# A change to a kernel

A Trainium2 kernel in Tile. Each change is traced through the code before it is run; then its result is given, and at the end why.

## The inputs

From the reference program:

~~~python
kernel_name = 'mk_metaformer_d4_conv_nchw128_50a030'
~~~

The reference program's inputs, by name, type and shape:

~~~text
x: float32 [4, 128, 64, 64]
L0_conv_w_reduce: float32 [32, 128]
L0_conv_b_reduce: float32 [32]
L0_conv_w_span: float32 [392, 32]
L0_conv_b_span: float32 [392]
L0_ffn_W: float32 [128, 128]
L0_ffn_V: float32 [128, 128]
L0_ffn_gamma: float32 [128]
L0_ffn_beta: float32 [128]
L1_conv_w_off: float32 [18, 128, 3, 3]
L1_conv_b_off: float32 [18]
L1_conv_w_mod: float32 [9, 128, 3, 3]
L1_conv_b_mod: float32 [9]
L1_conv_weight: float32 [128, 128, 3, 3]
L1_conv_bias: float32 [128]
L1_ffn_gate_w: float32 [64, 128]
L1_ffn_gate_b: float32 [64]
L1_ffn_weight1: float32 [64, 129, 512]
L1_ffn_weight2: float32 [64, 513, 128]
L2_conv_reweight: float32 [124, 128, 3, 3]
L2_conv_conv_w: float32 [4, 128, 3, 3]
L2_ffn_gate_w: float32 [64, 128]
L2_ffn_gate_b: float32 [64]
L2_ffn_weight1: float32 [64, 129, 512]
L2_ffn_weight2: float32 [64, 513, 128]
L3_conv_w_qkv: float32 [384, 128]
L3_conv_w_out: float32 [128, 128]
L3_conv_b_out: float32 [128]
L3_ffn_router_w: float32 [128, 8]
L3_ffn_router_b: float32 [8]
L3_ffn_expert_w: float32 [8, 128, 128]
L3_ffn_expert_b: float32 [8, 128]
~~~

## The kernel

This version passes the check below. Parts that the changes do not touch are left out, as marked.

~~~python
from contextlib import ExitStack
from functools import partial
import concourse.bass as bass
import concourse.tile as tile
from concourse import mybir
from concourse.masks import make_identity
from concourse._compat import with_exitstack
F32 = mybir.dt.float32
BF16 = mybir.dt.bfloat16
I32 = mybir.dt.int32
U32 = mybir.dt.uint32
AF = mybir.ActivationFunctionType
ALU = mybir.AluOpType
AX = mybir.AxisListType
PSUM = bass.MemoryType.PSUM
ENG = mybir.EngineType
ORDERED = {ENG.PE, ENG.Activation, ENG.DVE, ENG.Pool}
P = 128
B, H, W = 4, 64, 64
N = H * W
CH = 512
NCH = N // CH
ROWS = CH // W
NT = N // P
# ... lines 25 to 28 left out
        self.xs = xs
        self.ident = const.tile([P, P], F32, name="ident")
        make_identity(nc, self.ident)
        self.cent = const.tile([P, P], F32, name="cent")
        nc.vector.tensor_scalar_add(self.cent, self.ident, -1.0 / P)
        self.ewin = const.tile([P, 63], F32, name="ewin")
        nc.vector.memset(self.ewin, 0.0)
        nc.vector.memset(self.ewin[:, 31:32], 1.0 / P)
        self.eps = {}
# ... lines 38 to 41 left out
    def row_of_ones(self, n, j):
        return self.ident[0:n, j : j + 1].to_broadcast([n, P])
    def chunk(self, b, c):
        return self.xs[:, b, c * CH : (c + 1) * CH]
    def layernorm(self, batches, eps, dst, sb, ps, banks=2, deep=1):
        self.centred(batches, eps, dst, sb, ps, banks, deep)()
    def centred(self, batches, eps, dst, sb, ps, banks=2, deep=1):
# ... lines 49 to 51 left out
        pv = ps.tile([P, CH], F32, name="ln_var", tag="pv", bufs=deep)
        squares = []
# ... lines 54 to 72 left out
        nc.scalar.activation(rstd, pv, AF.Sqrt, bias=self.eps[eps])
# ... lines 74 to 91 left out
        pv = bank("pv")
        squares = []
# ... lines 94 to 115 left out
        nc.scalar.activation(rstd, pv, AF.Sqrt, bias=self.eps[eps])
# ... lines 117 to 132 left out
        ds, rstds = {}, {}
# ... lines 134 to 154 left out
        def scale(p, r):
            pbs = []
            for q in range(4):
                rows = slice(32 * q, 32 * q + 32)
                own = 32 * q + r
                pb = bank("pb")
                nc.tensor.matmul(
                    pb, self.ident[rows, own : own + 1].to_broadcast([32, P]), rstds[p][rows], start=True, stop=True
                )
                pbs.append(pb)
            for q, pb in enumerate(pbs):
                j = 4 * r + q
                scaled(n * p + j // NCH, j % NCH, ds.pop((p, j)), pb)
# ... lines 168 to 187 left out
    side = H + 2 * pad
# ... lines 189 to 206 left out
        dram = ctx.enter_context(tc.tile_pool(name="inv_dram", bufs=1, space=bass.MemoryType.DRAM))
# ... lines 208 to 211 left out
        bias = held.tile([P, UNITS, BLOCKS], F32, name="bspan", bufs=1)
# ... lines 213 to 233 left out
        with tc.tile_pool(name="inv_a", bufs=2) as sb, tc.tile_pool(name="inv_a_ps", bufs=2, space=PSUM) as ps:
# ... lines 235 to 254 left out
            def bank(tag="pd"):
                return ps.tile([P, CH], F32, name=f"inv_{tag}", tag=tag, bufs={"pd": 2, "pv": 1, "pb": 4, "pr": 1}[tag])
# ... lines 257 to 286 left out
        sb = ctx.enter_context(tc.tile_pool(name="inv", bufs=2))
        ps = ctx.enter_context(tc.tile_pool(name="inv_ps", bufs=1, space=PSUM))
        wspan = wspan.rearrange("p (i f n m) -> p i f n m", i=K, f=2, n=BLOCKS)
        wtap = [sb.tile([P, K, BLOCKS, 2 * t, 16], F32, name=f"wtap{t}", bufs=1) for t in (4, 3)]
        for half, eng in enumerate((nc.vector, nc.gpsimd)):
# ... lines 292 to 341 left out
        with tc.manual_schedule(engines=ORDERED):
# ... lines 343 to 359 left out
def recurrence(net, beside):
    tc, nc, ins = net.tc, net.nc, net.ins
    LEN, WARM, MOST, BLK = 32, 20, 1.05, 2
    SEGS = N // LEN
    PAIR = B // 2
    PART = CH // LEN
    with ExitStack() as ctx:
        sb = ctx.enter_context(tc.tile_pool(name="rnn", bufs=1))
# ... lines 368 to 383 left out
        scale = sb.tile([P, 1], F32, name="rnn_scale")
        shift = sb.tile([P, 1], F32, name="rnn_shift")
        norm = sb.tile([P, 1], F32, name="rnn_norm")
        beyond = sb.tile([1, 2], F32, name="rnn_beyond")
        flag = sb.tile([1, 1], I32, name="rnn_flag")
# ... lines 389 to 395 left out
        with (
            tc.tile_pool(name="rnn_a", bufs=1) as sa,
            tc.tile_pool(name="rnn_a_ps", bufs=1, space=PSUM) as pa,
            tc.manual_schedule(engines=ORDERED),
        ):
            def bank(tag="pd"):
                return pa.tile([P, CH], F32, name=f"rnn_{tag}", tag=tag, bufs={"pd": 3, "pv": 1, "pb": 4}[tag])
# ... lines 403 to 429 left out
        ps = ctx.enter_context(tc.tile_pool(name="rnn_ps", bufs=2, space=PSUM))
        sums = net.xs.rearrange("p b (s t) -> p t b s", t=LEN)
# ... lines 432 to 461 left out
        def begin():
            return [e[:, :, 0:SEGS] for e in ends]
        with tc.manual_schedule(engines=ORDERED):
# ... lines 465 to 468 left out
        with tc.manual_schedule(engines=ORDERED):
            sweep(0, True, begin())
    return made
class Sampling:
    def __init__(self, net, one, dram):
        tc, nc, ins = net.tc, net.nc, net.ins
        KK = 9
        SIDE = H + 2
# ... lines 477 to 490 left out
        self.bias = one.tile([P, 1], F32, name="dcn_bias")
# ... lines 492 to 513 left out
        dram = ctx.enter_context(net.tc.tile_pool(name="dcn_dram", bufs=1, space=bass.MemoryType.DRAM))
        one = ctx.enter_context(net.tc.tile_pool(name="dcn_early", bufs=1))
        deformable(net, recurrence(net, lambda: Sampling(net, one, dram)))
def deformable(net, sampling):
    tc, nc = net.tc, net.nc
    KK, PAD = 9, 1
    SIDE = H + 2
    NO = 3 * KK
    Q4 = 4
    BANKS = {"pt": 3, "out": 2, "pd": 1, "pv": 1}
    GATHERED = 14
    tables, woff, boff = sampling.tables, sampling.woff, sampling.boff
    wk, bias, grids = sampling.wk, sampling.bias, sampling.grids
    with ExitStack() as ctx:
        one = ctx.enter_context(tc.tile_pool(name="dcn", bufs=1))
        sb = ctx.enter_context(tc.tile_pool(name="dcn_s", bufs=2))
        ps = ctx.enter_context(tc.tile_pool(name="dcn_ps", bufs=2, space=PSUM))
        pads = padded_pair(net, one, PAD, "dcn_pad")
        def new(name, dtype=F32):
# ... lines 533 to 537 left out
            def bank(tag="pd" if b else "pt"):
                return ps.tile([P, CH], F32, name=f"dcn_{tag}", tag=tag, bufs=BANKS[tag])
# ... lines 540 to 737 left out
        parts = ps.tile([P, 2, P], F32, name="dcn_part", bufs=1)
        with tc.manual_schedule(engines=ORDERED):
# ... lines 740 to 744 left out
            def at(lag, do, *args):
                later.setdefault(n + lag, []).append(partial(do, *args))
# ... lines 747 to 780 left out
def expert_choice(net, layer):
    tc, nc, ins = net.tc, net.nc, net.ins
    E, D, HID = 64, P, 512
# ... lines 784 to 789 left out
    EARLY, LATE = 4, 1
    GONE = -3.0e38
    w1, w2 = ins[f"L{layer}_ffn_weight1"], ins[f"L{layer}_ffn_weight2"]
    with ExitStack() as ctx:
        dram = ctx.enter_context(tc.tile_pool(name="moe_dram", bufs=1, space=bass.MemoryType.DRAM))
# ... lines 795 to 808 left out
        FROM = E - EG
# ... lines 810 to 844 left out
            def bank(tag, name):
                return ps.tile([P, CH], F32, name=f"moe_{name}", tag=tag, bufs={"a": 3, "b": 3}.get(tag, 1))
# ... lines 847 to 1021 left out
        with (
            tc.tile_pool(name="moe_b", bufs=2) as sb,
            tc.tile_pool(name="moe_b_ps", bufs=2, space=PSUM) as ps,
            tc.tile_pool(name="moe_w_b", bufs=LATE) as late,
            tc.manual_schedule(engines=ORDERED),
        ):
            def first(g):
# ... lines 1029 to 1051 left out
            def second(g, act, t2):
                po = pos[g % 2]
# ... lines 1054 to 1081 left out
            for g in range(GROUPS + 3):
                if g < GROUPS:
                    hs[g], t2[g] = first(g)
                if 0 <= g - 1 < GROUPS:
                    act[g - 1] = turn(g - 1, hs.pop(g - 1))
                if 0 <= g - 2 < GROUPS:
                    outs[g - 2] = second(g - 2, act.pop(g - 2), t2.pop(g - 2))
                if 0 <= g - 3:
                    hand(g - 3, outs.pop(g - 3))
                for p in range(PAIRS):
                    if g == 1 + 5 * p:
                        nc.scalar.activation(exps, chosen[p], AF.Exp, bias=negs[p])
# ... lines 1094 to 1100 left out
        with tc.tile_pool(name="moe_c_ps", bufs=8, space=PSUM) as ps:
            for p in range(PAIRS):
                for c in range(NCH):
                    for i in range(2):
                        py = ps.tile([P, CH], F32, name="moe_py", tag="py")
                        part = slice(i * E, (i + 1) * E)
                        nc.tensor.matmul(
                            py, ots[p][part], chosen[p][part, c * CH : (c + 1) * CH], start=True, stop=True
                        )
                        xo = net.chunk(2 * p + i, c)
                        nc.vector.tensor_add(xo, xo, py)
def convolution(net):
    tc, nc, ins = net.tc, net.nc, net.ins
    KK, PAD, CLIPPED = 9, 1, 124
    with tc.tile_pool(name="conv", bufs=2) as sb, tc.tile_pool(name="conv_ps", bufs=2, space=PSUM) as ps:
# ... lines 1116 to 1122 left out
        def bank(tag="pd"):
            return ps.tile([P, CH], F32, name=f"conv_{tag}", tag=tag, bufs={"pd": 4, "po": 3, "pv": 1}[tag])
        def clipped(b):
            def inside(c):
                return pads[b % 2][:, PAD + c * ROWS : PAD + (c + 1) * ROWS, PAD : PAD + W]
            for n, _ in enumerate(net.normed(b, 1e-6, inside, sb, bank)):
                if n > NCH:
                    c2 = n - NCH - 1
                    for c in (2 * c2, 2 * c2 + 1):
                        nc.vector.tensor_scalar(inside(c), inside(c), -1.0, 1.0, op0=ALU.max, op1=ALU.min)
                yield
        with tc.manual_schedule(engines=ORDERED):
            for _ in clipped(0):
                pass
            side = iter(())
            for b in range(B):
                for _ in side:
                    pass
                side = clipped(b + 1) if b + 1 < B else iter(())
                for c in range(NCH):
                    po = bank("po")
                    for k in range(KK):
                        i, j = divmod(k, 3)
                        seen = pads[b % 2][:, c * ROWS + i : c * ROWS + i + ROWS, j : j + W]
                        nc.tensor.matmul(as_shape(po, seen), wk[:, k, :], seen, start=k == 0, stop=k == KK - 1)
                        if k % 4 == 3:
                            next(side, None)
                    xo = net.chunk(b, c)
                    nc.vector.tensor_add(xo, xo, po)
def attention(net):
    tc, nc, ins = net.tc, net.nc, net.ins
    HEADS, DH = 4, 32
# ... lines 1155 to 1164 stand in the diff
        bo = one.tile([P, 1], F32, name="att_bo")
        nc.sync.dma_start(bo, ins["L3_conv_b_out"])
        ones_b = one.tile([P, P], BF16, name="att_ones_b")
        nc.vector.memset(ones_b, 1.0)
        ones_f = one.tile([P, DH], F32, name="att_ones_f")
        nc.vector.memset(ones_f, 1.0)
        ident_b = one.tile([P, P], BF16, name="att_ident_b")
        nc.vector.tensor_copy(ident_b, net.ident)
# ... lines 1173 to 1463 stand in the diff
    QUADS = B * NCH // Q4
    with ExitStack() as ctx:
        one = ctx.enter_context(tc.tile_pool(name="top2", bufs=1))
        sb = ctx.enter_context(tc.tile_pool(name="top2_s", bufs=2))
        ps = ctx.enter_context(tc.tile_pool(name="top2_ps", bufs=2, space=PSUM))
        wr = one.tile([P, 32], F32, name="top2_wr")
        nc.sync.dma_start(wr, ins["L3_ffn_router_w"])
        br = one.tile([P, 1, E], F32, name="top2_br")
        nc.sync.dma_start(br[:, 0, :], ins["L3_ffn_router_b"].to_broadcast([P, E]))
        be = one.tile([P, Q4, P], F32, name="top2_be")
        nc.sync.dma_start(be, ins["L3_ffn_expert_b"].rearrange("r (q c) -> r q c", c=P))
        we = one.tile([P, E, P], F32, name="top2_we")
        nc.sync.dma_start(we, ins["L3_ffn_expert_w"].rearrange("e d c -> d e c"))
        number = one.tile([P, 16, E], I32, name="top2_number")
        nc.gpsimd.iota(number, pattern=[[0, 16], [1, E]], base=-E, channel_multiplier=0)
        rank = one.tile([P, 16, E], F32, name="top2_rank")
        nc.vector.tensor_scalar_mul(rank, number, -1.0)
        gates = []
        for i in range(2):
            t = one.tile([P, Q4, P], F32, name=f"top2_gates{i}")
            nc.vector.memset(t, 0.0)
            gates.append(t)
        def bank(tag):
            return ps.tile([P, CH], F32, name=f"top2_{tag}", tag=tag, bufs={"pw": 4}.get(tag, 2))
        def small(name, last=1):
            shape = [P, 16, last] if last > 1 else [P, 16]
            return sb.tile(shape, F32, name=f"top2_{name}", tag=f"top2_{name}")
        def of_token(t):
            return t.unsqueeze(2).to_broadcast([P, 16, E])
        def first_best(lg, name):
            most = small(f"most{name}")
            nc.vector.tensor_reduce(most, lg, AX.X, ALU.max)
            hit = small(f"hit{name}", E)
            nc.vector.tensor_tensor(hit, lg, of_token(most), ALU.is_equal)
            nc.vector.tensor_mul(hit, hit, rank)
            place = small(f"place{name}")
            nc.vector.tensor_reduce(place, hit, AX.X, ALU.max)
            nc.vector.tensor_tensor(hit, rank, of_token(place), ALU.is_equal)
            return most, hit
        def choose(pt, g):
            v = pt.rearrange("p (k q c) -> p k q c", k=Q4, q=Q4)
            rstd = sb.tile([P, Q4, Q4], F32, name="top2_rstd", tag="top2_rstd")
            nc.scalar.activation(rstd, v[:, :, :, E], AF.Sqrt, bias=net.eps[1e-5])
            nc.vector.reciprocal(rstd, rstd)
            lg = small("lg", E)
            lg4 = lg.rearrange("p (k q) e -> p k q e", q=Q4)
            nc.vector.tensor_mul(lg4, v[:, :, :, 0:E], rstd.unsqueeze(3).to_broadcast([P, Q4, Q4, E]))
            nc.vector.tensor_add(lg, lg, br.to_broadcast([P, 16, E]))
# ... lines 1512 to 1514 left out
            nc.vector.scalar_tensor_tensor(
                out=rest, in0=hit0, scalar=-3e38, in1=lg, op0=ALU.mult, op1=ALU.add
# ... lines 1517 to 1520 left out
            nc.scalar.activation(share1, share1, AF.Exp)
            yield
            nc.vector.tensor_scalar_add(share0, share1, 1.0)
            nc.vector.reciprocal(share0, share0)
# ... lines 1525 to 1536 left out
        def prepare(quad):
            b, r = divmod(quad, NCH // Q4)
            d = sb.tile([P, Q4, CH], F32, name="top2_d", tag="top2_d")
            squares = []
            for q in range(Q4):
                pd = bank("pd")
                nc.tensor.matmul(pd, net.cent, net.chunk(b, r * Q4 + q), start=True, stop=True)
                nc.scalar.copy(d[:, q, :], pd)
                sq = sb.tile([P, CH], F32, name="top2_sq", tag="top2_sq", bufs=4)
# ... lines 1546 to 1559 left out
            for k in range(Q4):
                tok = slice(k * P, (k + 1) * P)
# ... lines 1562 to 1572 left out
        def gated(quad, q, i):
            d, gt = made[quad]
            out = []
            for j in range(4):
                rows = slice(32 * j, 32 * j + 32)
                own = 32 * j + 2 * q + i
# ... lines 1579 to 1589 left out
        with tc.manual_schedule(engines=ORDERED):
# ... lines 1591 to 1593 left out
            side = iter(())
            for n, (quad, q, i) in enumerate(halves):
                if q == 0 and i == 0 and quad + 1 < QUADS:
                    side = prepare(quad + 1)
# ... lines 1598 to 1619 left out
def metaformer(ctx, tc, ins, out):
    nc = tc.nc
    const = ctx.enter_context(tc.tile_pool(name="const", bufs=1))
    xs = const.tile([P, B, N], F32, name="xs")
    for b in range(B):
        nc.sync.dma_start(xs[:, b, :], ins["x"][b])
    net = Net(tc, ins, out, const, xs)
# ... lines 1627 to 1660 left out
    bias = np.zeros((4, 4, 4, 2, 4, P), np.float32)
# ... lines 1662 to 1680 left out
~~~

## The check

Each version is built for the chip and then run in the instruction-level simulator with its race detector on. The run must end, and the outputs must be finite and agree with the reference within bounds. A version can fail by a data race, a semaphore race, a deadlock, NaN or inf, wrong values, a read of memory that it has not written, or a refusal by the build. The simulator fills memory that was never written with NaN and refuses most reads of bytes that still belong to an earlier tile. Tile gives a tile its slot at its first write; tiles of one tag take their slots in the order in which the code first writes them, while other ready work may be reordered; a deadlock over slots is found when the kernel is built.

## Change 1, to the kernel above

~~~diff
--- before.py
+++ after.py
@@ -1155,10 +1155,15 @@
     SCALE = DH ** (-0.5)
     QT = CH // P
     NG = B * NCH
-    LEAD = 6
+    LIMIT = 2.0 ** 60
     with ExitStack() as ctx:
         dram = ctx.enter_context(tc.tile_pool(name="att_dram", bufs=1, space=bass.MemoryType.DRAM))
         waiting = [dram.tile([P, N], F32, name=f"att_waiting{b}") for b in range(B)]
+        keys = [dram.tile([P, N], F32, name=f"att_keys{b}") for b in range(B)]
+        kept = dram.tile([B, P, N], F32, name="att_kept")
+        spread = dram.tile([B, NCH, CH], F32, name="att_spread")
+        for b in range(B):
+            nc.sync.dma_start(kept[b], net.xs[:, b, :])
         one = ctx.enter_context(tc.tile_pool(name="att", bufs=1))
         wo = one.tile([P, P], F32, name="att_wo")
         nc.sync.dma_start(wo, ins["L3_conv_w_out"])
@@ -1173,291 +1178,378 @@
         parts = one.tile([P, QT, P], BF16, name="att_parts")
         nc.vector.memset(parts, 0.0)
         cw = one.tile([P, 3 * P], F32, name="att_cw")
+        most = one.tile([P, NG], F32, name="att_most")
+        least = one.tile([P, NG], F32, name="att_least")
+        high = one.tile([32, 2], F32, name="att_high")
+        nc.vector.memset(high, 0.0)
+        flag = one.tile([1, 1], I32, name="att_flag")
         with tc.tile_pool(name="att_w", bufs=1) as wp, tc.tile_pool(name="att_w_ps", bufs=1, space=PSUM) as ps:
             wqkv = wp.tile([P, 3 * P], F32, name="att_wqkv")
             nc.sync.dma_start(wqkv, ins["L3_conv_w_qkv"])
             pw = ps.tile([P, CH], F32, name="att_pw")
             nc.tensor.matmul(pw[:, 0 : 3 * P], net.cent, wqkv, start=True, stop=True)
             nc.vector.tensor_copy(cw, pw[:, 0 : 3 * P])
-        sb = ctx.enter_context(tc.tile_pool(name="att_s", bufs=2))
-        ps = ctx.enter_context(tc.tile_pool(name="att_ps", bufs=1, space=PSUM))
-        def bank(tag, dtype=F32):
-            return ps.tile([P, CH], dtype, name=f"att_{tag}", tag=tag, bufs={"sc": 3}.get(tag, 1))
-        def banks():
-            return ps.tile([P, 2, CH], F32, name="att_mx", tag="mx", bufs=2)
-        def new_query():
-            return sb.tile([P, CH], F32, name="att_q", tag="att_q", bufs=3)
-        def pair():
-            return sb.tile([P, 2, CH], F32, name="att_pair", tag="att_pair", bufs=1)
-        state = {}
-        def project(b):
-            ks = sb.tile([P, N], F32, name="att_k", tag="att_k")
-            scale = sb.tile([P, CH], F32, name="att_scale", tag="att_scale", bufs=1)
-            turned = sb.tile([P, NCH, QT], F32, name="att_turned", tag="att_turned")
-            qs = {}
-            state[b] = (ks, qs, turned)
-            for c in range(0, NCH, 2):
-                pd = banks()
-                for i in range(2):
-                    nc.tensor.matmul(pd[:, i, :], net.cent, net.chunk(b, c + i), start=True, stop=True)
-                sq = pair()
-                nc.scalar.activation(sq, pd, AF.Square)
-                yield
-                pv = banks()[:, 0, :]
-                r = c // 4
-                for i in range(2):
-                    q = (c + i) % 4
-                    nc.tensor.matmul(
-                        pv[32 * q : 32 * q + 32], net.ewin[:, 31 - r : 63 - r], sq[:, i, :], start=True, stop=True
-                    )
-                rows = slice(32 * (c % 4), 32 * (c % 4) + 64)
-                if r == 0:
-                    nc.vector.tensor_copy(scale[rows], pv[rows])
-                else:
-                    nc.vector.tensor_add(scale[rows], scale[rows], pv[rows])
-                yield
-            nc.scalar.activation(scale, scale, AF.Sqrt, bias=net.eps[1e-6])
-            for i in range(QT):
-                part = scale[:, i * P : (i + 1) * P]
-                nc.vector.reciprocal(part, part)
-                yield
-            for c in range(0, NCH, 2):
-                pb = banks()
-                for i in range(2):
-                    rows = slice(32 * ((c + i) % 4), 32 * ((c + i) % 4) + 32)
-                    own = rows.start + c // 4
-                    nc.tensor.matmul(
-                        pb[:, i, :],
-                        net.ident[rows, own : own + 1].to_broadcast([32, P]),
-                        scale[rows],
-                        start=True,
-                        stop=True,
-                    )
-                for i in range(2):
-                    pk = bank("sc")
-                    nc.tensor.matmul(pk, cw[:, P : 2 * P], net.chunk(b, c + i), start=True, stop=True)
-                    k = ks[:, (c + i) * CH : (c + i + 1) * CH]
-                    nc.scalar.copy(k, pk)
-                    nc.vector.tensor_mul(k, k, pb[:, i, :])
-                q = None if b == 0 and c == 0 else pair()
-                for i in range(2):
-                    pq = bank("sc")
-                    nc.tensor.matmul(pq, cw[:, 0:P], net.chunk(b, c + i), start=True, stop=True)
-                    if q is None:
-                        qs[c + i] = new_query()
-                    into = qs[c + i] if q is None else q[:, i, :]
-                    nc.scalar.activation(into, pq, AF.Copy, scale=SCALE)
-                    nc.vector.tensor_mul(into, into, pb[:, i, :])
-                if q is not None:
-                    nc.sync.dma_start(waiting[b][:, c * CH : (c + 2) * CH].rearrange("p (i t) -> p i t", i=2), q)
-                yield
-            pt = banks()[:, 0, :]
-            for k in range(QT):
-                nc.tensor.transpose(pt[:, k * P : (k + 1) * P], scale[:, k * P : (k + 1) * P], net.ident)
-            nc.vector.tensor_copy(
-                turned.rearrange("p (r q) k -> p k q r", q=4),
-                pt.rearrange("p (k q r) -> p k q r", q=4, r=32)[:, :, :, 0 : NCH // 4],
-            )
-            yield
-        def query(b, c):
-            q = new_query()
-            nc.sync.dma_start(q, waiting[b][:, c * CH : (c + 1) * CH])
-            state[b][1][c] = q
-        vals = {}
-        def values(b, c):
-            if c == 0:
-                vals[b] = one.tile([P, NT, P], F32, name="att_vals", tag="att_vals")
-            pv = bank("sc").rearrange("p (t c) -> p t c", c=P)
-            for t in range(QT):
-                tok = slice((QT * c + t) * P, (QT * c + t + 1) * P)
-                nc.tensor.matmul(pv[:, t, :], net.xs[:, b, tok], cw[:, 2 * P : 3 * P], start=True, stop=True)
-            nc.vector.tensor_mul(
-                vals[b][:, QT * c : QT * (c + 1), :],
-                pv,
-                state[b][2][:, c, :].unsqueeze(2).to_broadcast([P, QT, P]),
-            )
-        lows = {}
-        def pass_a(g):
-            b, c = divmod(g, NCH)
-            ks, qs, _ = state[b]
-            q = qs[c]
-            low = sb.tile([P, QT, HEADS], F32, name="att_low", tag="att_low")
-            for t in range(QT):
-                most = sb.tile([P, HEADS, NCH], F32, name="att_most", tag="att_most")
-                for kc in range(NCH):
-                    for half in range(2):
-                        alone = g == 0 and half == 0
-                        pm = [bank("sc") for i in range(2)] if alone else banks()
-                        for i in range(2):
-                            h = 2 * half + i
-                            r = slice(h * DH, (h + 1) * DH)
+        with tc.tile_pool(name="att_s", bufs=2) as sb, tc.tile_pool(name="att_ps", bufs=1, space=PSUM) as ps:
+            ks = sb.tile([P, N], F32, name="att_k", bufs=1)
+            vals = sb.tile([P, NT, P], F32, name="att_vals", bufs=1)
+            def bank(dtype=F32):
+                return ps.tile([P, CH], dtype, name="att_m", tag="m", bufs=1)
+            def pair():
+                return ps.tile([P, 2, CH], F32, name="att_sc", tag="sc", bufs=3)
+            def new_query():
+                return sb.tile([P, CH], F32, name="att_q", tag="att_q", bufs=3)
+            state = {}
+            def project(b, bank):
+                scale = sb.tile([P, CH], F32, name="att_scale", tag="att_scale", bufs=1)
+                turned = sb.tile([P, NCH, QT], F32, name="att_turned", tag="att_turned")
+                qs = {}
+                state[b] = (qs, turned)
+                squares = []
+                for c in range(NCH):
+                    pd = bank()
+                    nc.tensor.matmul(pd, net.cent, net.chunk(b, c), start=True, stop=True)
+                    sq = sb.tile([P, CH], F32, name="att_sq", tag="att_sq", bufs=4)
+                    nc.scalar.activation(sq, pd, AF.Square)
+                    squares.append(sq)
+                    yield
+                    pk = bank()
+                    nc.tensor.matmul(pk, cw[:, P : 2 * P], net.chunk(b, c), start=True, stop=True)
+                    cols = slice(c * CH, (c + 1) * CH)
+                    if b == 0:
+                        nc.vector.tensor_copy(ks[:, cols], pk)
+                    else:
+                        k = sb.tile([P, CH], F32, name="att_kq", tag="att_kq")
+                        nc.vector.tensor_copy(k, pk)
+                        nc.sync.dma_start(keys[b][:, cols], k)
+                    yield
+                    if c % 4 == 3:
+                        pv = bank()
+                        r = c // 4
+                        for q in range(4):
                             nc.tensor.matmul(
-                                pm[i] if alone else pm[:, i, :],
-                                q[r, t * P : (t + 1) * P],
-                                ks[r, kc * CH : (kc + 1) * CH],
+                                pv[32 * q : 32 * q + 32],
+                                net.ewin[:, 31 - r : 63 - r],
+                                squares[4 * r + q],
                                 start=True,
                                 stop=True,
                             )
-                        if alone:
-                            for h in range(2):
-                                nc.vector.tensor_reduce(most[:, h, kc : kc + 1], pm[h], AX.X, ALU.max)
+                        if r == 0:
+                            nc.vector.tensor_copy(scale, pv)
                         else:
-                            nc.vector.tensor_reduce(most[:, 2 * half : 2 * half + 2, kc], pm, AX.X, ALU.max)
-                        if kc == NCH - 1 and half == 1:
-                            nc.vector.tensor_reduce(low[:, t, :], most, AX.X, ALU.max, negate=True)
-                            if t == QT - 1:
-                                finish_a(low, pm[:, 0, 0 : QT * HEADS])
+                            nc.vector.tensor_add(scale, scale, pv)
                         yield
-        def finish_a(low, left):
+                nc.scalar.activation(scale, scale, AF.Sqrt, bias=net.eps[1e-6])
+                for i in range(QT):
+                    part = scale[:, i * P : (i + 1) * P]
+                    nc.vector.reciprocal(part, part)
+                    yield
+                for r in range(NCH // 4):
+                    nc.sync.dma_start(spread[b, 4 * r : 4 * r + 4], scale[r:P:32])
+                pt = bank()
+                for k in range(QT):
+                    nc.tensor.transpose(pt[:, k * P : (k + 1) * P], scale[:, k * P : (k + 1) * P], net.ident)
+                nc.vector.tensor_copy(
+                    turned.rearrange("p (r q) k -> p k q r", q=4),
+                    pt.rearrange("p (k q r) -> p k q r", q=4, r=32)[:, :, :, 0 : NCH // 4],
+                )
+                ways = []
+                def way(c):
+                    by = sb.tile([P, CH], F32, name="att_by", tag="att_by")
+                    nc.sync.dma_start(by, spread[b, c : c + 1].to_broadcast([P, CH]))
+                    ways.append(by)
+                way(0)
+                way(1)
+                yield
+                for c in range(NCH):
+                    pq = bank()
+                    nc.tensor.matmul(pq, cw[:, 0:P], net.chunk(b, c), start=True, stop=True)
+                    near = b == 0 and c < 2
+                    q = qs[c] = new_query() if near else sb.tile([P, CH], F32, name="att_kq", tag="att_kq")
+                    nc.vector.scalar_tensor_tensor(
+                        out=q, in0=pq, scalar=SCALE, in1=ways[c], op0=ALU.mult, op1=ALU.mult
+                    )
+                    if c + 2 < NCH:
+                        way(c + 2)
+                    if not near:
+                        nc.sync.dma_start(waiting[b][:, c * CH : (c + 1) * CH], q)
+                    yield
+            def query(b, c):
+                q = new_query()
+                nc.sync.dma_start(q, waiting[b][:, c * CH : (c + 1) * CH])
+                state[b][0][c] = q
+            def next_keys(b, c):
+                nc.sync.dma_start(ks[:, c * CH : (c + 1) * CH], keys[b][:, c * CH : (c + 1) * CH])
+            def values(b, c):
+                pv = bank().rearrange("p (t c) -> p t c", c=P)
+                for t in range(QT):
+                    tok = slice((QT * c + t) * P, (QT * c + t + 1) * P)
+                    nc.tensor.matmul(pv[:, t, :], net.xs[:, b, tok], cw[:, 2 * P : 3 * P], start=True, stop=True)
+                nc.vector.tensor_mul(
+                    vals[:, QT * c : QT * (c + 1), :],
+                    pv,
+                    state[b][1][:, c, :].unsqueeze(2).to_broadcast([P, QT, P]),
+                )
+            lows, shifts = {}, {}
+            def begin(g):
+                b, c = divmod(g, NCH)
+                q, turned = state[b][0][c], state[b][1]
+                pm = bank().rearrange("p (h k) -> p h k", h=HEADS)
+                for h in range(HEADS):
+                    r = slice(h * DH, (h + 1) * DH)
+                    nc.tensor.matmul(pm[:, h, :], ks[r, c * CH : c * CH + P], q[r, 0:CH:QT], start=True, stop=True)
+                low = lows[g] = sb.tile([P, 2], F32, name="att_low", tag="att_low")
+                nc.vector.tensor_reduce(low, pm.rearrange("p (j i) k -> p j (i k)", j=2), AX.X, ALU.max)
+                nc.vector.tensor_scalar_mul(low, low, turned[:, c, 0:1])
+            def gather_shift(g):
+                pt = bank()
+                for j in range(2):
+                    nc.tensor.transpose(pt[0:1, j * P : (j + 1) * P], lows[g][:, j : j + 1], net.ident)
+                nc.vector.tensor_reduce(
+                    high[0:1], pt[0:1, 0 : 2 * P].rearrange("p (j k) -> p j k", j=2), AX.X, ALU.max, negate=True
+                )
+            def spread_shift(g):
+                pb = bank()
+                nc.tensor.matmul(pb[:, 0:2], net.row_of_ones(32, 0), high, start=True, stop=True)
+                shifts[g] = sb.tile([P, 2], F32, name="att_shift", tag="att_shift")
+                nc.vector.tensor_copy(shifts[g], pb[:, 0:2])
+            def scores(g, t, ex):
+                b, c = divmod(g, NCH)
+                q, turned = state[b][0][c], state[b][1]
+                pes = [pair(), pair()]
+                for h in range(HEADS):
+                    r = slice(h * DH, (h + 1) * DH)
+                    nc.tensor.matmul(
+                        pes[h // 2][:, h % 2, :], ks[r, t * P : (t + 1) * P], q[r], start=True, stop=True
+                    )
+                for two in range(2):
+                    nc.scalar.activation(
+                        ex[:, 2 * two : 2 * two + 2, :],
+                        pes[two],
+                        AF.Exp,
+                        bias=shifts[g][:, two : two + 1],
+                        scale=turned[:, t // QT, t % QT : t % QT + 1],
+                    )
+            def product(block, t, ex):
+                if t == 0:
+                    block["pv"] = ps.tile([P, CH], F32, name="att_pv", tag="pv", bufs=1)
+                for h in range(HEADS):
+                    r = slice(h * DH, (h + 1) * DH)
+                    nc.tensor.matmul(block["pv"][r], vals[:, t, r], ex[:, h, :], start=t == 0, stop=t == NT - 1)
+            BY_DMA = range(2, NT, 4)
+            RING = 5
+            def add_up(block, t, ex):
+                who = "dma" if t in BY_DMA else "dve"
+                if who not in block:
+                    if who == "dve" and "first" not in block:
+                        block["first"] = ex
+                        return
+                    block[who] = sb.tile([P, HEADS, CH], F32, name=f"att_{who}", tag=f"att_{who}")
+                    if who == "dma":
+                        nc.sync.dma_start(block[who], ex)
+                    else:
+                        nc.vector.tensor_add(block[who], block["first"], ex)
+                elif who == "dma":
+                    nc.gpsimd.dma_start(block[who], ex, accum_op=ALU.add)
+                else:
+                    nc.vector.tensor_add(block[who], block[who], ex)
+            def join(block):
+                nc.gpsimd.dma_start(block["dve"], block["dma"], accum_op=ALU.add)
+            def take(block):
+                block["hidden"] = sb.tile([P, CH], F32, name="att_hidden", tag="att_hidden", bufs=1)
+                nc.scalar.copy(block["hidden"], block["pv"])
+            def total(block, g):
+                po = bank()
+                for h in range(HEADS):
+                    nc.tensor.matmul(
+                        po[h * DH : (h + 1) * DH], ones_f, block["dve"][:, h, :], start=True, stop=True
+                    )
+                block["inv"] = sb.tile([P, CH], F32, name="att_inv", tag="att_inv", bufs=1)
+                nc.vector.tensor_copy(block["inv"], po)
+                nc.vector.tensor_reduce(most[:, g : g + 1], block["inv"], AX.X, ALU.max)
+                nc.vector.tensor_reduce(least[:, g : g + 1], block["inv"], AX.X, ALU.min)
+            def invert(block, i):
+                part = block["inv"][:, i * P : (i + 1) * P]
+                nc.vector.reciprocal(part, part)
+            def scale_hidden(block):
+                nc.gpsimd.tensor_mul(block["hidden"], block["hidden"], block["inv"])
+            def project_out(block, g):
+                po = bank()
+                for h in range(HEADS):
+                    r = slice(h * DH, (h + 1) * DH)
+                    nc.tensor.matmul(po[r], wo[:, r], block["hidden"], start=True, stop=True)
+                xo = net.chunk(*divmod(g, NCH))
+                nc.vector.scalar_tensor_tensor(out=xo, in0=po, scalar=bo, in1=xo, op0=ALU.add, op1=ALU.add)
+            with tc.manual_schedule(engines=ORDERED):
+                def of_pair():
+                    return pair()[:, 0, :]
+                for _ in project(0, of_pair):
+                    pass
+                begin(0)
+                gather_shift(0)
+                spread_shift(0)
+                side = iter(())
+                queue = {}
+                def at(slot, do, *args):
+                    queue.setdefault(slot, []).append(partial(do, *args))
+                before = None
+                for g in range(NG):
+                    b, c = divmod(g, NCH)
+                    block = {}
+                    if c == 2 and b + 1 < B:
+                        side = project(b + 1, bank)
+                    for t in range(NT):
+                        slot = g * NT + t
+                        ex = sb.tile([P, HEADS, CH], F32, name="att_ex", tag="att_ex", bufs=RING)
+                        scores(g, t, ex)
+                        if before:
+                            product(*before)
+                            if before[1] == NT - 1:
+                                take(before[0])
+                            add_up(*before)
+                        for do in queue.pop(slot, ()):
+                            do()
+                        if c == 0 and t % 4 == 0:
+                            values(b, t // 4)
+                        elif t in (1, 3, 5, 7, 14, 20, 22, 30):
+                            next(side, None)
+                        if c == NCH - 1 and b + 1 < B and t % 4 == 3:
+                            next_keys(b + 1, t // 4)
+                        if t == 16 and g + 2 < NG:
+                            query(*divmod(g + 2, NCH))
+                        if g + 1 < NG:
+                            for when, do in ((24, begin), (26, gather_shift), (28, spread_shift)):
+                                if t == when:
+                                    do(g + 1)
+                        before = (block, t, ex)
+                    at(slot + 5, join, block)
+                    at(slot + 10, total, block, g)
+                    for i in range(QT):
+                        at(slot + 11 + i, invert, block, i)
+                    at(slot + 16, scale_hidden, block)
+                    at(slot + 18, project_out, block, g)
+                product(*before)
+                take(block)
+                add_up(*before)
+                for slot in sorted(queue):
+                    for do in queue[slot]:
+                        do()
+                pt = bank()
+                beyond = sb.tile([1, 4], F32, name="att_beyond", bufs=1)
+                for j, (of, op) in enumerate(((most, ALU.max), (least, ALU.min))):
+                    nc.vector.tensor_reduce(of[:, 0:1], of, AX.X, op)
+                    nc.tensor.transpose(pt[0:1, j * P : (j + 1) * P], of[:, 0:1], net.ident)
+                    nc.vector.tensor_reduce(beyond[:, j : j + 1], pt[0:1, j * P : (j + 1) * P], AX.X, op)
+                nc.vector.tensor_scalar(beyond[:, 2:3], beyond[:, 0:1], LIMIT, None, op0=ALU.is_le)
+                nc.vector.tensor_scalar(beyond[:, 3:4], beyond[:, 1:2], 1.0 / LIMIT, None, op0=ALU.is_ge)
+                nc.vector.tensor_mul(beyond[:, 2:3], beyond[:, 2:3], beyond[:, 3:4])
+                nc.vector.tensor_scalar(beyond[:, 2:3], beyond[:, 2:3], -1.0, 1.0, op0=ALU.mult, op1=ALU.add)
+                nc.vector.tensor_copy(flag, beyond[:, 2:3])
+        attention_in_full(net, kept, flag, cw, wo, bo, ones_b, ones_f, ident_b, parts)
+def attention_in_full(net, kept, flag, cw, wo, bo, ones_b, ones_f, ident_b, parts):
+    tc, nc = net.tc, net.nc
+    HEADS, DH = 4, 32
+    SCALE = DH ** (-0.5)
+    QT = CH // P
+    with (
+        tc.tile_pool(name="full", bufs=1) as one,
+        tc.tile_pool(name="full_s", bufs=2) as sb,
+        tc.tile_pool(name="full_ps", bufs=1, space=PSUM) as ps,
+    ):
+        xb = one.tile([P, N], F32, name="full_x")
+        ks = one.tile([P, N], F32, name="full_k")
+        qs = one.tile([P, N], F32, name="full_q")
+        vals = one.tile([P, NT, P], F32, name="full_vals")
+        def bank(dtype=F32):
+            return ps.tile([P, CH], dtype, name="full_b", tag="b", bufs=4)
+        def head(h):
+            return slice(h * DH, (h + 1) * DH)
+        def prepared(c):
+            cols = slice(c * CH, (c + 1) * CH)
+            pd = bank()
+            nc.tensor.matmul(pd, net.cent, xb[:, cols], start=True, stop=True)
+            sq = sb.tile([P, CH], F32, name="full_sq", tag="sq")
+            nc.scalar.activation(sq, pd, AF.Square)
+            pv = bank()
+            nc.tensor.matmul(pv, net.ewin[:, 31:32].to_broadcast([P, P]), sq, start=True, stop=True)
+            by = sb.tile([P, CH], F32, name="full_by", tag="by")
+            nc.scalar.activation(by, pv, AF.Sqrt, bias=net.eps[1e-6])
+            nc.vector.reciprocal(by, by)
+            d = sb.tile([P, CH], F32, name="full_d", tag="d")
+            nc.vector.tensor_mul(d, by, pd)
+            return d
+        def projected(c, d):
+            cols = slice(c * CH, (c + 1) * CH)
+            pk = bank()
+            nc.tensor.matmul(pk, cw[:, P : 2 * P], d, start=True, stop=True)
+            nc.vector.tensor_copy(ks[:, cols], pk)
+            pq = bank()
+            nc.tensor.matmul(pq, cw[:, 0:P], d, start=True, stop=True)
+            nc.scalar.activation(qs[:, cols], pq, AF.Copy, scale=SCALE)
+            pv = bank()
+            for t in range(QT):
+                tok = slice(t * P, (t + 1) * P)
+                nc.tensor.matmul(pv[:, tok], d[:, tok], cw[:, 2 * P : 3 * P], start=True, stop=True)
+            nc.vector.tensor_copy(vals[:, QT * c : QT * (c + 1), :], pv.rearrange("p (t c) -> p t c", c=P))
+        def lowest(c):
+            low = sb.tile([P, QT, HEADS], F32, name="full_low", tag="low")
+            for t in range(QT):
+                tok = slice(c * CH + t * P, c * CH + (t + 1) * P)
+                most = sb.tile([P, HEADS, NCH], F32, name="full_most", tag="most")
+                for kc in range(NCH):
+                    for h in range(HEADS):
+                        pm = bank()
+                        nc.tensor.matmul(
+                            pm, qs[head(h), tok], ks[head(h), kc * CH : (kc + 1) * CH], start=True, stop=True
+                        )
+                        nc.vector.tensor_reduce(most[:, h, kc : kc + 1], pm, AX.X, ALU.max)
+                nc.vector.tensor_reduce(low[:, t, :], most, AX.X, ALU.max, negate=True)
             part = parts.rearrange("p t (h j) -> p t h j", h=HEADS)
-            left = left.rearrange("p (t h) -> p t h", h=HEADS)
-            nc.vector.tensor_copy(left, low)
             for j in range(3):
-                nc.vector.tensor_copy(part[:, :, :, j], left)
+                nc.vector.tensor_copy(part[:, :, :, j], low)
                 if j < 2:
-                    nc.vector.tensor_sub(left, left, part[:, :, :, j])
-        def bring(g):
-            pt = bank("sc", BF16)
+                    nc.vector.tensor_sub(low, low, part[:, :, :, j])
+            pt = bank(BF16)
             for t in range(QT):
                 nc.tensor.transpose(pt[:, t * P : (t + 1) * P], parts[:, t, :], ident_b)
-            rows = sb.tile([P, CH], BF16, name="att_rows", tag="att_rows")
+            rows = sb.tile([P, CH], BF16, name="full_rows", tag="rows")
             nc.vector.tensor_copy(rows, pt)
-            lows[g] = rows
-        def lowered(g, h, upto):
-            pe = bank("sc")
-            lower(pe, g, h, slice(0, upto))
-            return pe
-        def lower(pe, g, h, cols):
-            r = slice(h * DH, (h + 1) * DH)
-            nc.tensor.matmul(pe[:, cols], ones_b[r], lows[g][r, cols], start=cols.start == 0, stop=False)
-        def product(block, b, t, ex, half):
-            if t == 0 and half == 0:
-                block["pv"] = bank("pv")
-            cols = slice(half * CH // 2, (half + 1) * CH // 2)
-            for h in range(HEADS):
-                r = slice(h * DH, (h + 1) * DH)
-                nc.tensor.matmul(
-                    block["pv"][r, cols],
-                    vals[b][:, t, r],
-                    ex[:, h, cols],
-                    start=t == 0 and half == 0,
-                    stop=t == NT - 1 and half == 1,
-                )
-        def add_up(block, t, ex):
-            name = "sum" if t % 3 == 1 else "acc"
-            if t < 2:
-                block[name] = sb.tile([P, HEADS, CH], F32, name=f"att_{name}", tag=f"att_{name}", bufs=2)
-                if t == 1:
-                    nc.sync.dma_start(block["sum"], ex)
-                else:
-                    nc.gpsimd.tensor_copy(block["acc"], ex)
-            elif t % 3 == 1:
-                nc.gpsimd.dma_start(block["sum"], ex, accum_op=ALU.add)
-            else:
-                nc.gpsimd.tensor_add(block["acc"], block["acc"], ex)
-        def join(block):
-            nc.gpsimd.dma_start(block["sum"], block["acc"], accum_op=ALU.add)
-        def take(block):
-            block["hidden"] = sb.tile([P, CH], F32, name="att_hidden", tag="att_hidden", bufs=1)
-            nc.scalar.copy(block["hidden"], block["pv"])
-        def total(block):
-            po = bank("sc")
-            for h in range(HEADS):
-                nc.tensor.matmul(
-                    po[h * DH : (h + 1) * DH], ones_f, block["sum"][:, h, :], start=True, stop=True
-                )
-            block["inv"] = sb.tile([P, CH], F32, name="att_inv", tag="att_inv", bufs=1)
-            nc.vector.tensor_copy(block["inv"], po)
-        def invert(block, i):
-            part = block["inv"][:, i * P : (i + 1) * P]
-            nc.vector.reciprocal(part, part)
-        def scale(block):
-            nc.gpsimd.tensor_mul(block["hidden"], block["hidden"], block["inv"])
-        def project_out(block, g):
-            po = bank("sc")
-            for h in range(HEADS):
-                r = slice(h * DH, (h + 1) * DH)
-                nc.tensor.matmul(po[r], wo[:, r], block["hidden"], start=True, stop=True)
-            xo = net.chunk(*divmod(g, NCH))
-            nc.vector.scalar_tensor_tensor(out=xo, in0=po, scalar=bo, in1=xo, op0=ALU.add, op1=ALU.add)
-        with tc.manual_schedule(engines=ORDERED):
-            for _ in project(0):
-                pass
-            for i, _ in enumerate(pass_a(0)):
-                if i % 8 == 4:
-                    values(0, i // 8)
-            bring(0)
-            a = pass_a(1)
-            for _ in range(2 * LEAD):
-                next(a)
-            ahead = 1
-            side = iter(())
-            queue = {}
-            def at(slot, do, *args):
-                queue.setdefault(slot, []).append(partial(do, *args))
-            first = lowered(0, 2, CH // 2)
-            before = None
-            for g in range(NG):
-                b, c = divmod(g, NCH)
-                ks, qs, _ = state[b]
-                if c == 6 and b + 1 < B:
-                    side = project(b + 1)
-                block = {}
-                for t in range(NT):
-                    slot = g * NT + t
-                    ex = sb.tile([P, HEADS, CH], F32, name="att_ex", tag="att_ex", bufs=5)
-                    for half in range(2):
-                        next(a, None)
-                        heads = (2, 3) if half == 0 else (0, 1)
-                        lower(first, g, heads[0], slice(CH // 2, CH))
-                        scores = (first, lowered(g, heads[1], CH))
-                        for h, pe in zip(heads, scores):
-                            r = slice(h * DH, (h + 1) * DH)
-                            nc.tensor.matmul(pe, ks[r, t * P : (t + 1) * P], qs[c][r], start=False, stop=True)
-                            nc.scalar.activation(ex[:, h, :], pe, AF.Exp)
-                        if half == 0:
-                            first = lowered(g, 0, CH // 2)
-                        elif slot + 1 < NG * NT:
-                            first = lowered(g + (t == NT - 1), 2, CH // 2)
-                        if before:
-                            product(*before, half)
-                    if before:
-                        of, _, ot, oe = before
-                        if ot == NT - 1:
-                            take(of)
-                        add_up(of, ot, oe)
-                    for do in queue.pop(slot, ()):
-                        do()
-                    if c == 0 and b and t % 4 == 0:
-                        values(b, t // 4)
-                    if t == 20 and g + 2 < NG:
-                        query(*divmod(g + 2, NCH))
-                    if t == NT - LEAD - 1:
-                        for _ in a:
-                            pass
-                        ahead += 1
-                        if ahead < NG:
-                            if ahead % NCH == 0:
-                                for _ in side:
-                                    pass
-                            a = pass_a(ahead)
-                    if t == NT - 3 and g + 1 < NG:
-                        bring(g + 1)
-                    next(side, None)
-                    before = (block, b, t, ex)
-                at(slot + 4, join, block)
-                at(slot + 8, total, block)
-                for i in range(QT):
-                    at(slot + 9 + i, invert, block, i)
-                at(slot + 13, scale, block)
-                at(slot + 16, project_out, block, g)
-            for half in range(2):
-                product(*before, half)
-            take(block)
-            add_up(block, t, ex)
-            for slot in sorted(queue):
-                for do in queue[slot]:
-                    do()
+            return rows
+        def attended(c, rows):
+            cols = slice(c * CH, (c + 1) * CH)
+            po = ps.tile([P, CH], F32, name="full_po", tag="po", bufs=2)
+            pt = ps.tile([P, CH], F32, name="full_pt", tag="pt", bufs=2)
+            for t in range(NT):
+                for h in range(HEADS):
+                    pe = bank()
+                    nc.tensor.matmul(pe, ones_b[head(h)], rows[head(h)], start=True, stop=False)
+                    nc.tensor.matmul(
+                        pe, ks[head(h), t * P : (t + 1) * P], qs[head(h), cols], start=False, stop=True
+                    )
+                    ex = sb.tile([P, CH], F32, name="full_ex", tag="ex", bufs=4)
+                    nc.scalar.activation(ex, pe, AF.Exp)
+                    first, last = t == 0, t == NT - 1
+                    nc.tensor.matmul(po[head(h)], vals[:, t, head(h)], ex, start=first, stop=last)
+                    nc.tensor.matmul(pt[head(h)], ones_f, ex, start=first, stop=last)
+            inv = sb.tile([P, CH], F32, name="full_inv", tag="inv")
+            nc.vector.tensor_copy(inv, pt)
+            nc.vector.reciprocal(inv, inv)
+            hidden = sb.tile([P, CH], F32, name="full_hidden", tag="hidden")
+            nc.vector.tensor_mul(hidden, inv, po)
+            py = bank()
+            nc.tensor.matmul(py, wo, hidden, start=True, stop=True)
+            nc.vector.scalar_tensor_tensor(
+                out=xb[:, cols], in0=py, scalar=bo, in1=xb[:, cols], op0=ALU.add, op1=ALU.add
+            )
+        with tc.If(nc.values_load(flag[0:1, 0:1], min_val=0, max_val=1) > 0):
+            with tc.For_i(0, B, 1) as b:
+                nc.sync.dma_start(xb, kept[bass.ds(b, 1)].rearrange("o p n -> (o p) n"))
+                for c in range(NCH):
+                    projected(c, prepared(c))
+                for c in range(NCH):
+                    attended(c, lowest(c))
+                nc.sync.dma_start(kept[bass.ds(b, 1)].rearrange("o p n -> (o p) n"), xb)
+            for b in range(B):
+                nc.sync.dma_start(net.xs[:, b, :], kept[b])
 def top2_experts(net):
     tc, nc, ins = net.tc, net.nc, net.ins
     E, Q4 = 8, 4
~~~

### Trace

1. The diff, in order.
- Hunk 1: `LEAD` gives way to `LIMIT`; new DRAM tiles `keys`, `kept`, `spread`; `xs` is copied to `kept`.
- Hunk 2a: new SBUF tiles `most`, `least`, `high`, `flag`; PSUM tags become "m" (1 bank), "sc" (2 banks, bufs 3), "pv" (1); `ks` and `vals` become single tiles.
- Hunk 2b: `project` is rewritten; `scale` reaches the queries through `spread` by a partition-strided DMA, and the keys through `turned`.
- Hunk 2c: `begin`, `gather_shift`, `spread_shift` replace the exact maximum; `scores`, `product`, `add_up` and the slot queue are re-timed.
- Hunk 2d: `attention_in_full`, a fallback under `tc.If` and `tc.For_i`.

2. PSUM space. Main pool: 1 + 3×2 + 1 = 8 banks, with `att_w_ps` already closed. Fallback: 4 + 2 + 2 = 8. Both fit.

3. SBUF space in KiB per partition. Main phase: xs 64, ks 16, vals 16, q 6, scale 2, sq 8, kq 4, by 4, ex 40, dve 16, dma 16, hidden 2, inv 2, "att" and const about 5: about 201. The removed version held ks 32, vals 16, q 6, pair 4, scale 2, rows 2, ex 40, sum and acc 32, hidden and inv 4, 64 and 5: about 207. The new one is smaller. Fallback: 64 + 64 + about 32, well inside.

4. Slots in `project`. Does `sq` with bufs=4 block? `squares[0..3]` are read at c=3, before square 4 is written at c=4; 4..7 likewise at c=7. `att_by` has 2 slots: `way(c + 2)` follows the instruction that reads `ways[c]`. In `prepared`, `pd` stays live while `pv` takes a second of 4 slots. No cycle.

5. Pacing of `side`. Yields: 16 + 2 + 4 + 1 + 8 = 31. `next(side, None)` runs 8 times per c, from c=2 to c=7: 48 calls. Call 31 falls in c=5, ahead of `query(b + 1, 0)` at c=6, t=16. None of t = 1, 3, 5, 7, 14, 20, 22, 30 is caught by the `c == 0` branch there. `turned` has 2 slots, for b and b+1.

6. Single `ks` and `vals` across batches. `next_keys(b + 1, t // 4)` at t=3 overwrites columns 0..511 after `scores` for tiles 0..3; at t=31 columns 3584..4095 after tile 31. `begin(g + 1)` at t=24 reads columns 0..127, already the new batch's. `values(b, 0)` at t=0 follows `product(*before)` for t=31 of the old batch, and `values(b, 7)` at t=28 precedes the product of tile 28, traced at t=29. Tile tracks each pair.

7. `ex` ring of 5 and sums. `block["first"]` is ex(0), kept at t=1 and read at t=2; ex(5) reuses its slot later. Tile 2 starts "dma"; tiles 6, 10, ..., 30 accumulate from the GpSimd queue. ex(31) is added at next t=0, `join` runs at next t=4, `total` at t=9. The next block takes the second slot of each tag.

8. Indices. Row 32q + r of `scale` holds chunk 4r + q; the `ewin` window puts 1/P in column r. `scale[r:P:32]` gives rows r, 32+r, 64+r, 96+r to `spread[b, 4r..4r+3]`: a match. `turned[p, c, k]` is the scale of token c·512 + k·128 + p, which is key tile t = 4c + k, as `turned[:, t // QT, t % QT]` reads. The partition step of 32 sits in dim 0 of a DMA operand; whether the builder takes it the Trainium skill does not say. `high` is zeroed over 32 partitions before `row_of_ones(32, 0)` picks row 0. The shift is constant per head pair over keys, so it cancels in the division by `inv`.

9. TensorE writes into one bank in `begin`. `pm = bank().rearrange("p (h k) -> p h k", h=HEADS)` is one 2 KiB bank. For h = 0..3 the operands are `ks[r, c * CH : c * CH + P]` and `q[r, 0:CH:QT]`, with r = 0:32, 32:64, 64:96, 96:128. The start partition of the operands sets the row tile, so these are four row tiles. Each writes `pm[:, h, :]`: all 128 partitions, columns 128h..128h+127, so every quadrant of the same bank. Is anything between them? The four matmuls are consecutive on TensorE, touch disjoint bytes, and Tile gives two TensorE instructions queue order only. The Trainium skill, TensorE: Matmul & The Clock Gate, has matmuls of different row groups running concurrently, starting about 4 ns apart. The Trainium skill, PSUM — Partial Sum Buffer, states that different row tiles may not access one bank at the same time and that such writes raise a collision. The suspicion holds: a bank conflict, first at `begin(0)`, then for every g up to 31, whatever `flag` holds.

10. The same test elsewhere. `scores`: heads 0, 1 go to the two banks of `pes[0]`, heads 2, 3 to `pes[1]`, one bank per row tile; the removed `pass_a` separated them the same way. `product`, `total`, `project_out` and the variance matmuls use full-height operands with column tiles on disjoint quadrants, so each `start` clears only its own quadrant. In `attended` both matmuls into `pe` use the row tile `head(h)`, and each head takes a fresh `bank()`. All of these close; `begin` is the only place with several row tiles in one tile.

11. Operand legality. `nc.vector.tensor_mul(d, by, pd)`, `tensor_mul(hidden, inv, po)` and each `scalar_tensor_tensor` take one PSUM input. GpSimd's `tensor_mul` is SBUF only. `bank(BF16)` is written by a transpose. `most` and `least` have all 32 columns written by `total` before the final reduce; `beyond` columns 0..3 are written before they are read. `kept` is written before `project_out` changes `xs`, by Tile's tracking. `tc.If` with `values_load` and a nested `For_i` rests on builder behaviour that the printed lines do not settle.

12. Weighing. Space, slots, pacing and indices close. The one fault shown by the printed lines is step 9: four row-tile matmuls into one PSUM bank with only queue order, met before the first `scores` on every schedule. A refusal of the strided DMA or the conditional block is possible but not shown. The forecast is a PSUM bank conflict, a data race.

Verdict before the run: it fails with a data race (chance of passing: 14 in 100).

### Result

The version failed with a data race.

~~~text
PsumBankConflict: PSUM bank conflict (core 0): PE WRITE(att_m_31422) and the earlier PE WRITE(att_m_31422) both use PSUM bank 6, partitions 0-31, and nothing orders them: the earlier instruction is PE instruction #9121 and engine PE is only synchronized with PE instructions through #9117. PSUM collision: two Tensor Engine matmuls from different row tiles (stationary operands at SBUF partitions 0 and 32, tiling mode 32x128) write the same PSUM bank quadrant (partitions 0-127 and 0-127) without ordering. The PE array runs different row tiles of one tiling mode concurrently; on trn2 this is NRT error 1004 (PSUM_COLLISION) at 4 or more fp32 columns per matmul and silently wrong sums at 1-2 columns.
Prior Instruction I-31423 :  PE Matmult out=[dt.float32@att_m_31422_set:[[512, 128], [1, 128]]] in=[dt.float32@att_q_31374_set:[[512, 32], [4, 128]], dt.float32@att_k_31281_set:[[4096, 32], [1, 128]]] start_tensor_calc=True stop_tensor_calc=True tile_size=(32, 128) tile_position=(0, 0) 
Current Instruction I-31424 :  PE Matmult out=[dt.float32@att_m_31422_set+128:[[512, 128], [1, 128]]] in=[dt.float32@att_q_31374_set+16384:[[512, 32], [4, 128]], dt.float32@att_k_31281_set+131072:[[4096, 32], [1, 128]]] start_tensor_calc=True stop_tensor_calc=True tile_size=(32, 128) tile_position=(32, 0) 
~~~

## Trying a fix

Step 9 found this fault. `att_m_31422` is `pm` in `begin`; PE #9121 is ordered only through #9117, and I-31423 and I-31424 are heads 0 and 1, at row tiles 0 and 32 of bank 6. A repair must give each head its own bank.

~~~diff
--- before.py
+++ after.py
@@ -1294,10 +1294,15 @@
                 b, c = divmod(g, NCH)
                 q, turned = state[b][0][c], state[b][1]
-                pm = bank().rearrange("p (h k) -> p h k", h=HEADS)
+                pms = [pair(), pair()]
                 for h in range(HEADS):
                     r = slice(h * DH, (h + 1) * DH)
-                    nc.tensor.matmul(pm[:, h, :], ks[r, c * CH : c * CH + P], q[r, 0:CH:QT], start=True, stop=True)
+                    nc.tensor.matmul(
+                        pms[h // 2][:, h % 2, 0:P], ks[r, c * CH : c * CH + P], q[r, 0:CH:QT], start=True, stop=True
+                    )
+                tops = sb.tile([P, HEADS], F32, name="att_tops", tag="att_tops")
+                for j in range(2):
+                    nc.vector.tensor_reduce(tops[:, 2 * j : 2 * j + 2], pms[j][:, :, 0:P], AX.X, ALU.max)
                 low = lows[g] = sb.tile([P, 2], F32, name="att_low", tag="att_low")
-                nc.vector.tensor_reduce(low, pm.rearrange("p (j i) k -> p j (i k)", j=2), AX.X, ALU.max)
+                nc.vector.tensor_reduce(low, tops.rearrange("p (j i) -> p j i", j=2), AX.X, ALU.max)
                 nc.vector.tensor_scalar_mul(low, low, turned[:, c, 0:1])
             def gather_shift(g):
~~~

The two `pair()` tiles hold four banks, one per row tile, as in `scores`, so the reported conflict cannot recur. Tag "sc" keeps 3 slots and PSUM stays at 8 banks; each pair is freed by its own reduce, so no wait cycle forms. `tops` adds two small slots. The maximum is unchanged. The remaining risk is a fault behind `begin(0)`: the timing of the accumulating DMAs, or the conditional fallback, neither of which the first run reached. Chance of passing: 84 in 100.

The patched version passed the check.

The run confirms that with four banks the version passes; it does not show whether the fallback branch executed, and the patched version was not run on a chip. The patch cures the fault and keeps the sampled maximum. It gives up the use of tag "m" here: `begin` now takes two of the three "sc" slots that `scores` uses. "A repair must give each head its own bank" is too strong: an explicit ordering would also do. No other printed place breaks this rule.

## Why change 1 failed

The rule: two TensorE matmuls from different row tiles of one tiling mode may not write the same PSUM bank and quadrant without ordering. The message and the Trainium skill, PSUM — Partial Sum Buffer, both state it. Disjoint columns give no protection. The removed `pass_a` gave each head its own bank.

A chip would be harmed: each matmul writes 128 fp32 columns, and both sources give error 1004 at 4 or more (not run on a chip).

The trace in hindsight. Step 9 decided it, with the right lines and rule.

Step 10 is false in "`begin` is the only place with several row tiles in one tile". `scores` puts heads 0 and 1 into the one tile `pes[0]`, each in its own bank. The statement holds per bank, not per tile.

Step 3 rested on an estimate, "about 5", for the pools "att" and `const`, of which only `const` is partly left out.

The failing version was built and ran, so the doubts of steps 8, 11 and 12 are settled for the build: it accepted `scale[r:P:32]` and `tc.If` with the nested `For_i`. The patched version passed, but no message shows whether the fallback branch was executed. The trace named no second fault, and the run of the patched version showed none.

To carry over. When per-head matmuls slice their operands at partitions 0, 32, 64 and 96, check the bank that each output lands in. Packing the outputs of different row tiles of one tiling mode as column ranges of one bank on shared quadrants collides unless the writes are ordered, so give each row tile its own bank or order the writes.
